# A change to a kernel

A Trainium2 kernel in Tile. Each change is traced through the code before it is run; then its result is given, and at the end why.

## The inputs

From the reference program:

~~~python
kernel_name = 'mk_xattn_ffn_d2_seqx_r8_12bbb5'
~~~

The reference program's inputs, by name, type and shape:

~~~text
x: float32 [4, 512, 128]
ctx_1024: float32 [4, 32, 128]
L0_xattn_ln_m_g: float32 [128]
L0_xattn_ln_m_b: float32 [128]
L0_xattn_ln_l_g: float32 [128]
L0_xattn_ln_l_b: float32 [128]
L0_xattn_Wq: float32 [128, 1024]
L0_xattn_Wkv: float32 [128, 2048]
L0_xattn_Wout: float32 [1024, 128]
L0_ffn_router_w: float32 [128, 8]
L0_ffn_router_b: float32 [8]
L0_ffn_w1: float32 [8, 128, 1024]
L0_ffn_w2: float32 [8, 512, 128]
L1_xattn_w_q: float32 [128, 128]
L1_xattn_w_kv: float32 [128, 16]
L1_xattn_w_concat: float32 [128, 128]
L1_ffn_Wr: float32 [128, 8]
L1_ffn_Wg: float32 [8, 128, 256]
L1_ffn_Wu: float32 [8, 128, 256]
L1_ffn_Wd: float32 [8, 256, 128]
~~~

## The kernel

This version passes the check below. Parts that the changes do not touch are left out, as marked.

~~~python
from contextlib import ExitStack
import numpy as np
import concourse.bass as bass
import concourse.tile as tile
from concourse import mybir
from concourse._compat import with_exitstack
F32 = mybir.dt.float32
F32R = mybir.dt.float32r
I32 = mybir.dt.int32
AF = mybir.ActivationFunctionType
ALU = mybir.AluOpType
AX = mybir.AxisListType
PSUM = bass.MemoryType.PSUM
DRAM = bass.MemoryType.DRAM
B, S, D = 4, 512, 128
# ... lines 16 to 21 stand in the diff
_C = {}
# ... lines 23 to 29 stand in the diff
C_N, C_A = _n, _C["sel"].start
def const_array():
    c = np.zeros((128, C_N), np.float32)
    p = np.arange(128)
    c[:, _C["id"]] = np.eye(128)
    c[:, _C["one"]] = 1.0
    c[:, _C["u"]] = p[:, None] < p[None, :]
    c[0, _C["e0"]] = 1.0
    c[64, _C["e64"]] = 1.0
    for h in range(4):
# ... lines 40 to 48 stand in the diff
    ctx, tc, x, ctx_in, lmg, lmb, llg, llb, Wq, Wkv, Wout, rw, rb, w1, w2,
    wq1, wkv1, wcat, Wr, Wg, Wu, Wd, cst_in, out,
):
    nc = tc.nc
    E = ctx.enter_context
    ET = mybir.EngineType
    pass
    one = E(tc.tile_pool(name="one", bufs=1))
    p2 = E(tc.tile_pool(name="p2", bufs=2))
    dr = E(tc.tile_pool(name="dr", bufs=1, space=DRAM))
    psS = E(tc.tile_pool(name="psS", bufs=3, space=PSUM))
    psC = E(tc.tile_pool(name="psC", bufs=2, space=PSUM))
    psV = E(tc.tile_pool(name="psV", bufs=1, space=PSUM))
    psM = E(tc.tile_pool(name="psM", bufs=2, space=PSUM))
# ... lines 63 to 65 left out
    def fbank():
        return bank(*fill[0])
    now = [0]
    todo = {}
    def at(hs, f, *args):
        assert hs >= now[0]
        todo.setdefault(hs, []).append((lambda: f(*args)) if args else f)
    def later(k, f, *args):
        at(now[0] + k, f, *args)
    def tick():
        q = todo.get(now[0], [])
        while q:
            q.pop(0)()
        todo.pop(now[0], None)
        now[0] += 1
    def drain():
        while todo:
            tick()
    def mm(out, lhsT, rhs, start=True, stop=True):
        return nc.tensor.matmul(out, lhsT, rhs, start=start, stop=stop)
    def mm3(out, lhs, rhs, start=True, stop=True, key=None):
        ins = mm(out, lhs[0], rhs[0], start, False)
        if key:
            held(ins, key)
        mm(out, lhs[0], rhs[1], False, False)
        mm(out, lhs[1], rhs[0], False, stop)
    def sub_hi(eng, lo, full, hi):
        eng.tensor_tensor(lo, full, hi.bitcast(F32), ALU.subtract)
    def dup(dst, src):
        nc.sync.dma_start(dst.bitcast(F32), src.bitcast(F32))
    mark = {}
    def held(ins, key):
        tc.add_manual_dep(
            ins.ins, mark[key].ins.name,
            mybir.DependencyInfo(mybir.DependencyClass.Sync, mybir.DependencyReason.DATA), reason="kept off the start",
        )
    def pin(ins):
        if "exp" in mark:
# ... lines 104 to 109 stand in the diff
            t = p2.tile([128, NT, 6], F32, name="ln_st", tag="ln_st")
            mv = p2.tile([128, NT, 2], F32, name="ln_mv", tag="ln_mv")
            for i in range(n):
                nc.vector.bn_stats(t[:, i, :], src[:, i, :])
            for i in range(n):
                nc.vector.bn_aggr(mv[:, i, :], t[:, i, :])
            ve = p2.tile([128, NT], F32, name="ln_ve", tag="ln_ve")
            if twice:
# ... lines 118 to 126 stand in the diff
                ins = nc.vector.tensor_scalar(
                    dst[:, i, :], src[:, i, :], mv[:, i, 0:1], rs[:, i : i + 1],
                    ALU.subtract, ALU.mult,
                )
                if i == 0:
                    pin(ins)
        return stats, apply
    def transposed(z):
        ps = fbank()
        for i in range(NT):
            nc.tensor.transpose(ps[:, i * 128 : (i + 1) * 128], z[:, i, :], ident)
        return ps
    xs = one.tile([128, B * NT, 128], F32, name="xs")
    cst = one.tile([128, C_A], F32, name="cst")
    def load_x(b):
        ld = nc.sync.dma_start(xs[:, b * NT : (b + 1) * NT, :], x[b].rearrange("(t p) d -> p t d", p=128))
        if b:
            held(ld, "third")
    cx = one.tile([128, NT, 128], F32, name="cx", tag="rec")[:, 0:1, :]
# ... lines 146 to 153 stand in the diff
    for i, p in enumerate((llg, llb, lmg, lmb)):
        (nc.sync if i < 2 else nc.gpsimd).dma_start(gb[:, i : i + 1], p.rearrange("(p o) -> p o", o=1))
    rws = one.tile([128, NE], F32, name="rws")
    rbs = one.tile([128, NE], F32, name="rbs")
    wrs = one.tile([128, NE], F32, name="wrs")
    wo = one.tile([128, 8, 128], F32, name="wo", tag="wo")
    selm = one.tile([128, 128], F32R, name="selm")
    wp = one.tile([128, 6144], F32R, name="wp", tag="wp")
    whi = wp[:, 0:3072].rearrange("p (i c) -> p i c", i=3)
# ... lines 163 to 165 left out
    big = one.tile([128, NS * 4096], F32R, name="big")
    stk = big.rearrange("p (s k i c) -> p s k i c", s=NS, k=4, i=2)
    RA, RB, LA, LB = ([stk[:, s, k] for s in range(NS)] for k in range(4))
    Ahi = one.tile([128, B, H, CK], F32R, name="Ahi")
    Alo = one.tile([128, B, H, CK], F32R, name="Alo")
    vcz = [one.tile([128, H, DH], F32, name=f"vcz{i}") for i in range(2)]
    vcd = dr.tile([B, CK, H, DH], F32, name="vcd")
    dens = [dr.tile([4, 512], F32, name=f"den{i}") for i in range(2)]
    with tc.tile_pool(name="raw", bufs=1) as raw:
# ... lines 175 to 178 left out
        nc.sync.dma_start(cst[:, 128:], cst_in[:, 128:C_A])
        for v in vcz:
            nc.gpsimd.memset(v, 0.0)
        def split_w(i, c, eng, key=None):
            ins = nc.scalar.copy(whi[:, i, c], wraw[:, i, c])
            if key:
                held(ins, key)
            sub_hi(eng, wlo[:, i, c], wraw[:, i, c], whi[:, i, c])
        lat, V, mcx = {}, {}, {}
        def prep_batch(b):
            z = one.tile([128, NT, 128], F32, name="lnz", tag="lnz")
            n1 = layer_norm(z, xs[:, b * NT : (b + 1) * NT, :], NT, True)
# ... lines 191 to 193 left out
            def ev():
                hi = p2.tile([128, 512], F32R, name="lathi", tag="lathi")
                lo = p2.tile([128, 512], F32R, name="latlo", tag="latlo")
                ins = nc.scalar.activation(hi, st["ps"], AF.Identity, bias=gb[:, 1:2], scale=gb[:, 0:1])
                mark.setdefault("lat", ins)
                st["lf"] = one.tile([128, 512], F32, name="latf", tag="latf")
                nc.vector.tensor_scalar(st["lf"], st["ps"], gb[:, 0:1], gb[:, 1:2], ALU.mult, ALU.add)
                lat[b] = (hi, lo)
            def lo_():
                hi, lo = lat[b]
                sub_hi(nc.vector, lo, st["lf"], hi)
            return [n1[0], n1[1], tr, ev, lo_]
        def proj_q(b, pr):
            s = (b * 8 + pr) % NS
            sl = slice(pr * 128, pr * 128 + 128)
            ra, rb_ = RA[s], RB[s]
            ps = bank(psM, "m")
            mm3(ps, (Wt[0][0][:, sl], Wt[0][1][:, sl]), lat[b])
            nc.scalar.copy(ra[0:64, 0, :], ps[0:64, :])
            ins = (nc.scalar.copy if b + pr else nc.vector.tensor_copy)(ra[64:128, 1, :], ps[64:128, :])
            mark.setdefault("proj", ins)
            dup(ra[64:128, 0, :], ra[0:64, 0, :])
            dup(ra[0:64, 1, :], ra[64:128, 1, :])
            def lo():
                sub_hi(nc.vector, rb_[0:64, 0, :], ps[0:64, :], ra[0:64, 0, :])
                sub_hi(nc.vector, rb_[64:128, 1, :], ps[64:128, :], ra[64:128, 1, :])
            later(1, lo)
        def proj_k(b, pr):
# ... lines 222 to 230 left out
            def lo():
# ... lines 232 to 234 left out
        def proj_v(b, g, hh):
# ... lines 236 to 240 left out
            for i in range(2):
                ts = slice((hh * 2 + i) * 128, (hh * 2 + i) * 128 + 128)
# ... lines 243 to 257 left out
        def prep_ctx():
            cn = raw.tile([128, 1, 128], F32, name="cn")
# ... lines 260 to 330 left out
        def coarse(b, pr):
# ... lines 332 to 344 left out
            def g1():
# ... lines 346 to 348 left out
                ins = nc.scalar.copy(mT, ps[0:8, 0:128])
# ... lines 350 to 359 left out
        acc, osb, P4, half, psvs = {}, {}, {}, {}, {}
        def s_tile(b, pr, i, kt):
# ... lines 362 to 367 left out
            P = pP.tile([128, 512], F32, name="P", tag="P")
            mark["exp"] = nc.scalar.activation(P, ps, AF.Exp, scale=DH ** -0.5)
            return P
        def ctx_tile(b, g):
# ... lines 372 to 377 left out
            P = p2.tile([128, 512], F32, name="P4", tag="P4")
# ... lines 379 to 385 left out
                a = pA.tile([128, 512], F32, name="acc", tag="acc")
# ... lines 387 to 415 left out
        def den(b, g):
# ... lines 417 to 419 left out
            r = one.tile([128, 512], F32, name="rec", tag="rec")
# ... lines 421 to 439 left out
            later(9, mul, 1)
        def outproj(b, g):
            ps = fbank()
            for t in range(NT):
                for pp in range(2):
                    o = osb[(b, g * 2 + pp)]
                    mm(ps[:, t * 128 : t * 128 + 128], o[:, t * 128 : t * 128 + 128], wo[:, g * 2 + pp, :],
                       pp == 0, pp == 1)
            xt = xs[:, b * NT : (b + 1) * NT, :].rearrange("p t d -> p (t d)")
            later(1, lambda: nc.vector.tensor_tensor(xt, ps, xt, ALU.add))
        c0, c1, v0, v1 = slice(0, 128), slice(128, 1024), slice(0, 256), slice(256, 1024)
# ... lines 451 to 465 left out
        drain()
        proj_q(0, 0)
        cfs[4]()
        sraw = one.tile([128, 512], F32, name="sraw", tag="rec")[:, 0 : C_N - C_A]
        held(nc.sync.dma_start(sraw, cst_in[:, C_A:]), "lat")
        for d, a in ((wo, Wout.rearrange("(p r) d -> r p d", r=128)), (rws, rw), (rbs, rb.partition_broadcast(128)), (wrs, Wr)):
            held(nc.sync.dma_start(d, a), "lat")
        cs = {k: sraw[:, v.start - C_A : v.stop - C_A] for k, v in _C.items() if v.start >= C_A}
        def stacks(k):
            cp = nc.scalar.copy if k else nc.vector.tensor_copy
            fs = (
                cp(stk[0:64, k, 3, 1, :], bc(cs["e0"][0:64], [64, 512])),
                cp(stk[64:65, k, 3, 0, :], bc(cs["e64"][64:65], [1, 512])),
                nc.scalar.copy(stk[0:64, k, 1, 1, :], bc(cs["e64"][0:64], [64, 512])),
            )
            for f in fs:
                if k:
                    held(f, "proj")
        stacks(0)
        fs = coarse(0, 0)
        for f in fs[:-2] + ctx_max(0, 0, 4) + fs[-2:]:
            f()
        drain()
        cfs[5]()
        cfs[6]()
        c1, c2 = slice(128, 256), slice(256, 1024)
# ... lines 492 to 496 left out
        nc.vector.tensor_copy(selm, cs["sel"])
        for i in (1, 0):
            split_w(i, c2, nc.gpsimd, "proj")
        cfs[7](range(1, B))
        for k in range(1, NS):
            stacks(k)
        prep_vctx(cpar)
    pO = E(tc.tile_pool(name="pO", bufs=4))
    pP = E(tc.tile_pool(name="pP", bufs=10))
# ... lines 506 to 534 stand in the diff
                for t in range(NT):
                    mm(ps[:, t * NE : t * NE + NE], st["zT"][:, t * 128 : t * 128 + 128], self.w)
                i = self.bs.index(b) * NT
                dst = self.lg[:, i : i + NT, :]
                pl = ps[:, 0 : NT * NE].rearrange("p (t e) -> p t e", e=NE)
                if self.bias is None:
                    nc.vector.tensor_copy(dst, pl)
                else:
                    nc.vector.tensor_tensor(dst, pl, bc(self.bias[:, None, :], [128, NT, NE]), ALU.add)
            return [s, a, tr, lg]
        def top(self, src):
            n = self.n
            desc = bc(cst[:, None, _C["desc"]], [128, n, NE])
            m = sm.tile([128, n, 1], F32, name="mx", tag="mx", bufs=2)
            nc.vector.tensor_reduce(m[:, :, 0], src, AX.X, ALU.max)
            q = sm.tile([128, n, NE], F32, name="q", tag="q", bufs=2)
            nc.vector.tensor_tensor(q, src, bc(m, [128, n, NE]), ALU.is_equal)
            nc.vector.tensor_tensor(q, q, desc, ALU.mult)
            k = sm.tile([128, n, 1], F32, name="k", tag="k", bufs=2)
            nc.vector.tensor_reduce(k[:, :, 0], q, AX.X, ALU.max)
            O = sm.tile([128, n, NE], F32, name="O", tag="O", bufs=2)
            nc.vector.tensor_tensor(O, q, bc(k, [128, n, NE]), ALU.is_equal)
            return m, O
        def choose(self):
            n, lg = self.n, self.lg
            m1, O1 = self.top(lg)
            self.Os = [O1]
            if self.topk == 1:
                ex = sm.tile([128, n, NE], F32, name="ex", tag="q", bufs=2)
                nc.vector.tensor_tensor(ex, lg, bc(m1, [128, n, NE]), ALU.subtract)
                nc.scalar.activation(ex, ex, AF.Exp)
                self.ex = ex
                self.Ot = O1
            else:
                l2 = sm.tile([128, n, NE], F32, name="l2", tag="l2")
                nc.vector.scalar_tensor_tensor(l2, O1, -3.0e38, lg, ALU.mult, ALU.add)
                m2, O2 = self.top(l2)
                self.Os.append(O2)
                d = sm.tile([128, n], F32, name="dl", tag="dl")
                nc.vector.tensor_tensor(d, m2[:, :, 0], m1[:, :, 0], ALU.subtract)
                nc.scalar.activation(d, d, AF.Exp)
                self.ex = d
# ... lines 577 to 597 stand in the diff
                s = sm.tile([128, n], F32, name="ws", tag="ws")
                nc.vector.tensor_reduce(s, self.ex, AX.X, ALU.add)
                w = one.tile([128, n], F32, name=f"w{self.key}")
                nc.vector.reciprocal(w, s)
                self.wts = [w]
            else:
                s = sm.tile([128, n], F32, name="ws", tag="ws")
                nc.vector.tensor_scalar(s, self.ex, 1.0, None, ALU.add)
                wa = one.tile([128, n], F32, name=f"wa{self.key}")
                wb = one.tile([128, n], F32, name=f"wb{self.key}")
                nc.vector.reciprocal(wa, s)
                nc.vector.tensor_tensor(wb, wa, self.ex, ALU.mult)
# ... lines 610 to 663 stand in the diff
        def regs():
            _, v = nc.values_load_multi_w_load_instructions(
                r.ti[0:1, :], engines=[mybir.EngineType.PE], min_val=0, max_val=NE - 1,
                skip_runtime_bounds_check_because="the expert number is clamped to 0..7 where it is computed",
# ... lines 668 to 685 stand in the diff
            ps = bank(psM, "m")
            nc.tensor.transpose(ps[:, 0:128], xt[j // LD][:, j % LD, :], ident)
            xx = p2.tile([128, 4, 128], F32R, name="xx", tag="P4")
            xh, xl = xx[:, 0], xx[:, 1]
            nc.scalar.copy(xh, ps[:, 0:128])
            sub_hi(nc.vector, xl, ps[:, 0:128], xh)
            xT[j] = (xh, xl)
        def Hs(j):
            if j >= r.ntl:
                return
            e, xx = es[j], xT.pop(j)
            h = [bank(psS, "s") for _ in range(nch // 2)]
            for c, ps in enumerate(h):
# ... lines 699 to 701 left out
            th = pP.tile([128, 512], F32, name="th", tag="P")[:, 0:F]
            nc.scalar.activation(th, a, AF.Tanh, scale=0.5)
            nc.vector.scalar_tensor_tensor(th, th, 1.0, a, ALU.add, ALU.mult)
            nc.vector.scalar_tensor_tensor(th, th, 0.5, g, ALU.mult, ALU.mult)
            act[j] = th
        def T(j):
            if not 0 <= j < r.ntl:
# ... lines 709 to 712 left out
                nc.tensor.transpose(ps[:, c * 128 : c * 128 + 128], th[:, c * 128 : c * 128 + 128], ident)
            aTs[j] = aT = pP.tile([128, 512], F32, name="aT", tag="P")[:, 0:F]
            nc.scalar.copy(aT, ps[:, 0:F])
        def Y(j):
            if not 0 <= j < r.ntl:
                return
            aT = aTs.pop(j)
            py = bank(psV, "v")
            for c in range(nch):
# ... lines 722 to 755 stand in the diff
    m16 = bc(cst[:, _C["m16"]][:, :, None], [128, H, CK])
    def prep_l1():
# ... lines 758 to 764 stand in the diff
            nc.sync.dma_start(st["wk"], wkv1)
            nc.sync.dma_start(st["wc"], wcat)
        def b_():
            ps = fbank()
            nc.tensor.transpose(ps[:, 0:128], st["cx"], ident)
            nc.tensor.transpose(ps[:, 128:256], st["wq"], ident)
            st["cT"] = one.tile([128, 512], F32, name="cT1", tag="rec")
            nc.scalar.copy(st["cT"][:, 0:256], ps[:, 0:256])
            wt = st["cT"][:, 256:512].rearrange("p (i h c) -> p i h c", i=2, c=8)
            for i in range(2):
                nc.vector.tensor_copy(wt[:, i], bc(st["wk"][:, None, i * 8 : i * 8 + 8], [128, 16, 8]))
        def c():
            ps = fbank()
            for i in range(2):
                mm(ps[:, i * 128 : i * 128 + 128], st["cT"][:, 256 + i * 128 : 384 + i * 128], st["cT"][:, 0:128])
            kv = one.tile([128, 512], F32, name="kv1", tag="latf")[:, 0:256]
            nc.scalar.copy(kv, ps[:, 0:256])
            st["kv"] = kv.rearrange("p (a b k) -> p a b k", a=2, b=B)
        fs += [a, None, b_, None, c, None]
        def d(b, i):
            bd = pA.tile([128, H, CK], F32, name="bd", tag="acc")
            nc.vector.tensor_tensor(bd, bc(st["kv"][:, i, b, None, :], [128, H, CK]), m16, ALU.mult)
            st[("bd", i, b)] = bd
        def e(b):
            ps = fbank()
            mm(ps, st["cT"][:, 128:256], st[("bd", 0, b)].rearrange("p h k -> p (h k)"))
            nc.scalar.copy(Mh[:, b], ps)
            sub_hi(nc.vector, Ml[:, b], ps, Mh[:, b])
        def f(b):
            ps = fbank()
            bd = st[("bd", 1, b)]
            for j in range(4):
                mm(ps[:, j * 128 : j * 128 + 128], bd[:, j * 4 : j * 4 + 4, :].rearrange("p h k -> p (h k)"), st["wc"])
            nc.scalar.copy(VW[b], ps)
        for b in range(B):
            fs += [lambda b=b: d(b, 0), lambda b=b: d(b, 1), lambda b=b: e(b), lambda b=b: f(b)]
        return fs
    def attn1_prep(b):
        st = {}
        z = pA.tile([128, NT, 128], F32, name="z1", tag="acc")
        s, a = layer_norm(z, xs[:, b * NT : (b + 1) * NT, :], NT)
        def tr():
            st["ps"] = transposed(z)
            zh = p2.tile([128, 512], F32R, name="zh", tag="lathi")
            nc.scalar.copy(zh, st["ps"])
            zl = p2.tile([128, 512], F32R, name="zl", tag="latlo")
# ... lines 811 to 813 left out
    def attn1_tile(st, b, t):
        ts = slice(t * 128, t * 128 + 128)
        q = {}
        def s():
            q["s"] = fbank()
            mm3(q["s"], (st["z"][0][:, ts], st["z"][1][:, ts]), (Mh[:, b], Ml[:, b]))
        def mx():
            s3 = q["s"].rearrange("p (h k) -> p h k", k=CK)
            q["m"] = sm.tile([128, H, 1], F32, name="mx1", tag="mx1", bufs=2)
            nc.vector.tensor_reduce(q["m"][:, :, 0], s3, AX.X, ALU.max)
            q["P"] = pA.tile([128, H, CK], F32, name="P1", tag="acc")
            nc.vector.tensor_tensor(q["P"], s3, bc(q["m"], [128, H, CK]), ALU.subtract)
            nc.scalar.activation(q["P"], q["P"], AF.Exp, scale=8.0 ** -0.5)
        def su():
            d = sm.tile([128, H, 1], F32, name="sm1", tag="sm1", bufs=2)
            nc.vector.tensor_reduce(d[:, :, 0], q["P"], AX.X, ALU.add)
            rc = sm.tile([128, H, 1], F32, name="rc1", tag="rc1", bufs=2)
            nc.vector.reciprocal(rc, d)
            nc.gpsimd.tensor_tensor(q["P"], q["P"], bc(rc, [128, H, CK]), ALU.mult)
        def tr():
# ... lines 834 to 837 left out
            q["T"] = pA.tile([128, 512], F32, name="PT", tag="acc")
            nc.scalar.copy(q["T"], ps)
        def o():
# ... lines 841 to 843 left out
            xt = xs[:, b * NT + t, :]
# ... lines 845 to 869 left out
    def gu_load():
        v = [p2.tile([128, NT, 256], F32, name=f"gu{i}", tag="V").rearrange("p a c -> p (a c)") for i in range(2)]
        v.append(one.tile([128, 8, 128], F32, name="gu2", tag="wo").rearrange("p a c -> p (a c)"))
        r = [p2.tile([128, 512], F32, name=f"gu{i}", tag="R") for i in (3, 4)]
        we["g"] = [v[e // 2][:, e % 2 * 512 : e % 2 * 512 + 512] for e in range(6)] + r
        for e in range(NE):
            nc.scalar.dma_start(we["g"][e][:, 0:256], Wg[e])
            nc.scalar.dma_start(we["g"][e][:, 256:512], Wu[e])
# ... lines 878 to 880 left out
    def wcol(n, o):
        return lambda e, c: big[:, bass.ds(e * n + o + c * 512, 512)]
    def wdn(n, o):
        return lambda e, c: we["t"][:, bass.ds(e * n + o + c * 128, 128)]
# ... lines 885 to 892 left out
    drain()
    r0 = [Route(f"0{i}", bs, rws, rbs, 1) for i, bs in enumerate(GROUPS)]
    def run_at(h, fs, step=1):
        for i, f in enumerate(fs):
            if f is not None:
                at(h + i * step, f)
        return h + len(fs) * step
    def at_list(h, ks, fs):
        for k, f in zip(ks, fs):
            at(h + k, f)
    pend = []
    base = now[0]
    def slot(u):
        cur, nx, nx2, pv, pv2 = U(u), U(u + 1), U(u + 2), U(u - 1), U(u - 2)
        h0 = base + u * 16
        if pv2:
            at(h0 + 4, outproj, *pv2)
        if pv:
            at(h0 + 8, den, *pv)
        if u == 0:
            for i, pr in enumerate((1, 2, 3)):
                at(h0 + i * 3, proj_q, 0, pr)
                at(h0 + i * 3 + 1, proj_k, 0, pr)
                for k, f in enumerate(coarse(0, pr)):
                    at(h0 + 3 + k // 4 if i == 0 else h0 + 3 + i * 4 + k // 2, f)
            at(h0 + 5, proj_v, 0, 1, 0)
            at(h0 + 14, proj_v, 0, 1, 1)
        elif nx:
            b, g = nx
            at(h0 + 0, proj_q, b, g * 2 + 1)
            at(h0 + 1, proj_k, b, g * 2 + 1)
            for h, f in zip((0, 1, 2, 2, 3, 3, 4, 5, 5, 6), coarse(b, g * 2)):
                at(h0 + h, f)
            for h, f in zip((6, 7, 8, 9, 9, 10, 11, 12, 12, 13), coarse(b, g * 2 + 1)):
                at(h0 + h, f)
            at(h0 + 3, proj_v, b, g, 0)
            at(h0 + 14, proj_v, b, g, 1)
            if g == 0:
                at(h0 + 6, load_vcz, b)
        if nx2:
            b, g = nx2
            if g == 3 and b + 1 < B:
                at(h0 + 8, load_x, b + 1)
            if g == 0:
                for h, f in zip((0, 5, 6, 7, 8), prep_batch(b)):
                    at(h0 + h, f)
                for h, f in zip((11, 13, 14, 15), ctx_max(b)):
# ... lines 940 to 962 stand in the diff
            at(h0, space)
            for e in range(6):
                at(h0 + e, w1_load, e)
            for e in range(4):
                at(h0 + 3 + e * 3, w1_split, e, nc.vector)
            at(h0 + 6, w1_load, 6)
            at(h0 + 9, w1_load, 7)
            at(h0 + 12, w2_load, 0)
            at(h0 + 14, w2_load, 2)
        b, g = units[u]
        for n in range(8):
# ... lines 974 to 978 left out
            pend.append((b, pr, kt, Ps))
            tick()
            if len(pend) > 1:
                av(*pend.pop(0))
            tick()
    while pend:
        av(*pend.pop(0))
    fill[0] = (psC, "c")
    mark.pop("exp")
    h = now[0]
    at(h, den, *units[15])
    at(h + 3, outproj, *units[14])
    at(h + 11, outproj, *units[15])
    for e in range(4, 8):
        w1_split(e, nc.vector)
# ... lines 994 to 1007 stand in the diff
                for k, f in attn1_tile(st, b, t):
# ... lines 1009 to 1053 stand in the diff
    "L0_ffn_w2", "L1_xattn_w_q", "L1_xattn_w_kv", "L1_xattn_w_concat", "L1_ffn_Wr", "L1_ffn_Wg",
    "L1_ffn_Wu", "L1_ffn_Wd",
]
def kernel(**inputs):
    import concourse.bacc as _bacc
    from concourse.bass_utils import run_bass_kernel_spmd as _run
    nc = _bacc.Bacc("TRN2", target_bir_lowering=False, num_devices=1)
    arrays, args = {}, []
    for name in _INS:
        a = np.ascontiguousarray(inputs[name])
        arrays[f"in_{name}_dram"] = a
        args.append(nc.dram_tensor(f"in_{name}_dram", a.shape, mybir.dt.from_np(a.dtype), kind="ExternalInput").ap())
    c = const_array()
    arrays["in_const_dram"] = c
    args.append(nc.dram_tensor("in_const_dram", c.shape, F32, kind="ExternalInput").ap())
    args.append(nc.dram_tensor("out_0_dram", (B, S, D), F32, kind="ExternalOutput").ap())
# ... lines 1070 to 1073 left out
~~~

## The check

Each version is built for the chip and then run in the instruction-level simulator with its race detector on. The run must end, and the outputs must be finite and agree with the reference within bounds. A version can fail by a data race, a semaphore race, a deadlock, NaN or inf, wrong values, a read of memory that it has not written, or a refusal by the build. The simulator fills memory that was never written with NaN and refuses most reads of bytes that still belong to an earlier tile. Tile gives a tile its slot at its first write; tiles of one tag take their slots in the order in which the code first writes them, while other ready work may be reordered; a deadlock over slots is found when the kernel is built.

## Change 1, to the kernel above

~~~diff
--- before.py
+++ after.py
@@ -16,6 +16,7 @@
 H, DH = 16, 64
 CK = 32
 NT = S // 128
+AHEAD = 6
 NE = 8
 EPS = 1e-5
 GROUPS = ((0, 1), (2, 3))
@@ -23,7 +24,7 @@
 _n = 0
 for _k, _w in (
     ("id", 128), ("one", 128), ("u", 128),
-    ("m16", 16), ("desc", 8), ("tri", 64), ("s128", 20), ("j", 48), ("sel", 128), ("e0", 1), ("e64", 1),
+    ("m16", 16), ("desc", 8), ("tri", 64), ("s128", 20), ("j", 128), ("tok", 24), ("slot", 40), ("sel", 128), ("e0", 1), ("e64", 1),
 ):
     _C[_k] = slice(_n, _n + _w)
     _n += _w
@@ -40,9 +41,11 @@
         c[64 + h, _C["sel"].start + h * CK : _C["sel"].start + (h + 1) * CK] = 1.0
     c[:, _C["m16"]] = (p[:, None] // 8) == np.arange(16)[None]
     c[:, _C["desc"]] = NE - np.arange(NE)
-    c[:, _C["tri"]] = (np.arange(NE)[None, :] <= np.arange(NE)[:, None]).reshape(1, 64)
+    c[:, _C["tri"]] = 128 * (np.arange(NE)[None, :] < np.arange(NE)[:, None]).reshape(1, 64)
     c[:, _C["s128"]] = 128 * np.arange(20)
-    c[:, _C["j"]] = np.arange(48)
+    c[:, _C["j"]] = np.arange(128)
+    c[:, _C["tok"]] = p[:, None] + 128 * np.arange(24) + 1
+    c[:, _C["slot"]] = p[:, None] + 128 * np.arange(40) + 1
     return c
 @with_exitstack
 def tile_block(
@@ -104,6 +107,16 @@
             held(ins, "exp")
     def bc(ap, shape):
         return ap.to_broadcast(shape)
+    def rsqrt(v, n):
+        y = p2.tile([128, NT], F32, name="ln_rs", tag="ln_rs")[:, :n]
+        t = p2.tile([128, NT], F32, name="ln_t", tag="ln_t")[:, :n]
+        nc.vector.tensor_copy(t, v.bitcast(I32))
+        nc.vector.tensor_scalar(y.bitcast(I32), t, -0.5, 1597463007.0, ALU.mult, ALU.add)
+        for _ in range(4):
+            nc.vector.scalar_tensor_tensor(t, y, -0.5, y, ALU.mult, ALU.mult)
+            nc.vector.tensor_tensor(t, t, v, ALU.mult)
+            nc.vector.scalar_tensor_tensor(y, t, 1.5, y, ALU.add, ALU.mult)
+        return y
     def layer_norm(dst, src, n, twice=False):
         st = {}
         def stats():
@@ -118,9 +131,7 @@
                 nc.vector.tensor_scalar(ve[:, :n], mv[:, :n, 1], 1.0 + EPS, EPS * EPS, ALU.mult, ALU.add)
             else:
                 nc.vector.tensor_scalar(ve[:, :n], mv[:, :n, 1], EPS, None, ALU.add)
-            rs = p2.tile([128, NT], F32, name="ln_rs", tag="ln_rs")
-            nc.gpsimd.tensor_tensor(rs[:, :n], ve[:, :n], nhalf[:, :n], ALU.pow)
-            st["mv"], st["rs"] = mv, rs
+            st["mv"], st["rs"] = mv, rsqrt(ve[:, :n], n)
         def apply():
             mv, rs = st["mv"], st["rs"]
             for i in range(n):
@@ -146,8 +157,6 @@
     load_x(0)
     nc.scalar.dma_start(cx[:, 0, :], ctx_in.rearrange("b k d -> (b k) d"))
     nc.sync.dma_start(cst[:, 0:128], cst_in[:, 0:128])
-    nhalf = one.tile([128, 4], F32, name="nhalf")
-    nc.gpsimd.memset(nhalf, -0.5)
     ident, ones = cst[:, _C["id"]], cst[:, _C["one"]]
     ones32 = ones[:, 0:32]
     gb = one.tile([128, 4], F32, name="gb")
@@ -506,29 +515,28 @@
     pA = E(tc.tile_pool(name="pA", bufs=6))
     sm = E(tc.tile_pool(name="sm", bufs=1))
     bufs, scat = {}, {}
-    def mkbuf(key, ntl):
-        xd = dr.tile([ntl * 128, 128], F32, name=f"xd{key}")
-        yd = dr.tile([ntl * 128, 128], F32, name=f"yd{key}")
-        zero = one.tile([128, 512], F32, name="zero", tag="rec")[:, 0:128]
-        held(nc.gpsimd.memset(zero, 0.0), "coarse")
-        nc.sync.dma_start(xd.rearrange("(j p) d -> p j d", p=128), bc(zero[:, None, :], [128, ntl, 128]))
-        bufs[key], scat[key] = (xd, yd), []
+    bufs, scat = {}, {}
     class Route:
         def __init__(self, key, bs, w, bias, topk):
             self.key, self.bs, self.w, self.bias, self.topk = key, bs, w, bias, topk
             self.n = len(bs) * NT
             self.ntl = self.n * topk + NE - 1
-            self.z = {}
-            self.ready = False
+            self.N = self.n * 128
+            bufs[key] = (
+                dr.tile([self.N, 128], F32, name=f"zd{key}"),
+                dr.tile([topk * self.N + self.ntl * 128, 128], F32, name=f"yd{key}"),
+            )
+            scat[key] = []
             self.lg = sm.tile([128, self.n, NE], F32, name=f"lg{key}", tag="lg", bufs=2)
         def logits(self, b):
-            z = sm.tile([128, NT, 128], F32, name="zr", tag="zr", bufs=2)
-            self.z[b] = z
+            z = one.tile([128, NT, 128], F32, name="zr", tag="lnz")
             s, a = layer_norm(z, xs[:, b * NT : (b + 1) * NT, :], NT)
             st = {}
             def tr():
+                i = self.bs.index(b) * 512
+                nc.sync.dma_start(bufs[self.key][0][i : i + 512, :].rearrange("(t p) d -> p t d", p=128), z)
                 ps = transposed(z)
-                st["zT"] = pP.tile([128, 512], F32, name="zT", tag="P")
+                st["zT"] = pA.tile([128, 512], F32, name="zT", tag="acc")
                 nc.scalar.copy(st["zT"], ps)
             def lg():
                 ps = fbank()
@@ -577,21 +585,15 @@
                 self.Ot = sm.tile([128, n, NE], F32, name="Ot", tag="Ot")
                 nc.vector.tensor_tensor(self.Ot, O1, O2, ALU.add)
         def counts(self):
-            n, cur, k = self.n, self.Ot, 1
-            while k < n:
-                nxt = sm.tile([128, n, NE], F32, name="C", tag="C", bufs=2)
-                nc.vector.tensor_copy(nxt[:, 0:k, :], cur[:, 0:k, :])
-                nc.vector.tensor_tensor(nxt[:, k:n, :], cur[:, k:n, :], cur[:, 0 : n - k, :], ALU.add)
-                cur, k = nxt, k * 2
-            ex = sm.tile([128, n, NE], F32, name="Cx", tag="Cx")
-            nc.vector.tensor_tensor(ex, cur, self.Ot, ALU.subtract)
-            ps = fbank()
-            fl = lambda a: a.rearrange("p t e -> p (t e)")
-            mm(ps[:, 0 : n * NE], cst[:, _C["u"]], fl(self.Ot), True, False)
-            mm(ps[:, 0 : n * NE], ones, fl(ex), False, True)
-            mm(ps[:, n * NE : n * NE + NE], ones, cur[:, n - 1, :])
-            self.ps = sm.tile([128, (n + 1) * NE], F32, name="cn", tag="cn")
-            nc.scalar.copy(self.ps, ps[:, 0 : (n + 1) * NE])
+            n = self.n
+            self.ps = ps = fbank()
+            O = self.Ot.rearrange("p t e -> p (t e)")
+            N = n * NE
+            mm(ps[:, 0:N], cst[:, _C["u"]], O, True, False)
+            for k in range(1, n):
+                mm(ps[:, k * NE : N], ones, O[:, 0 : N - k * NE], False, k == n - 1)
+            for k in range(n):
+                mm(ps[:, N : N + NE], ones, O[:, k * NE : k * NE + NE], k == 0, k == n - 1)
         def weights(self):
             n = self.n
             if self.topk == 1:
@@ -610,54 +612,75 @@
                 self.wts = [wa, wb]
         def places(self):
             n, ntl, ps = self.n, self.ntl, self.ps
-            cnt = sm.tile([128, NE, 1], F32, name="cnt", tag="cnt")
-            nc.vector.tensor_copy(cnt[:, :, 0], ps[:, n * NE : n * NE + NE])
             g = sm.tile([128, NE, n], F32, name="g", tag="l2")
             s128 = cst[:, None, _C["s128"]][:, :, 0:n]
+            cnt = ps[:, n * NE : n * NE + NE][:, :, None]
             nc.vector.tensor_tensor(g, bc(cnt, [128, NE, n]), bc(s128, [128, NE, n]), ALU.is_gt)
             nt = sm.tile([128, 1, NE], F32, name="nt", tag="nt")
             nc.vector.tensor_reduce(nt[:, 0, :], g, AX.X, ALU.add)
             g2 = sm.tile([128, NE, NE], F32, name="g2", tag="g2")
             tri = cst[:, _C["tri"]].rearrange("p (a b) -> p a b", b=NE)
             nc.vector.tensor_tensor(g2, bc(nt, [128, NE, NE]), tri, ALU.mult)
-            end = sm.tile([128, 1, NE], F32, name="end", tag="end")
-            nc.vector.tensor_reduce(end[:, 0, :], g2, AX.X, ALU.add)
             base = sm.tile([128, 1, NE], F32, name="base", tag="base")
-            nc.vector.tensor_tensor(base, end, nt, ALU.subtract)
-            nc.vector.tensor_scalar(base, base, 128.0, None, ALU.mult)
+            nc.vector.tensor_reduce(base[:, 0, :], g2, AX.X, ALU.add)
             rk = sm.tile([128, n, NE], F32, name="rk", tag="Cx")
             pr = ps[:, 0 : n * NE].rearrange("p (t e) -> p t e", e=NE)
             nc.vector.tensor_tensor(rk, pr, bc(base, [128, n, NE]), ALU.add)
             self.pos = []
-            for i, O in enumerate(self.Os):
+            for O in self.Os:
                 w = sm.tile([128, n, NE], F32, name="pw", tag="q", bufs=2)
                 nc.vector.tensor_tensor(w, rk, O, ALU.mult)
-                pf = sm.tile([128, n], F32, name="pf", tag="pf")
-                nc.vector.tensor_reduce(pf, w, AX.X, ALU.add)
-                pi = one.tile([128, n], I32, name=f"pos{self.key}{i}")
-                nc.vector.tensor_copy(pi, pf)
-                self.pos.append(pi)
-            te = pP.tile([128, 512], F32, name="te", tag="P")[0:1, 0 : ntl * NE].rearrange("p (j e) -> p j e", e=NE)
-            jj = cst[0:1, _C["j"]][:, 0:ntl, None]
-            nc.vector.tensor_tensor(te, bc(end[0:1], [1, ntl, NE]), bc(jj, [1, ntl, NE]), ALU.is_le)
+                pf = sm.tile([128, n, 1], F32, name="pf", tag="pf", bufs=2)
+                nc.vector.tensor_reduce(pf[:, :, 0], w, AX.X, ALU.add)
+                hi = sm.tile([128, n, 1], F32, name="hi", tag="hi", bufs=2)
+                nc.vector.tensor_scalar(hi, pf, 1.0 / 128, -0.498046875, ALU.mult, ALU.add)
+                nc.vector.tensor_scalar(hi, hi, 12582912.0, -12582912.0, ALU.add, ALU.add)
+                nc.vector.scalar_tensor_tensor(pf, hi, -128.0, pf, ALU.mult, ALU.add)
+                self.pos.append((hi, pf))
+            end = sm.tile([128, 1, NE], F32, name="end", tag="end")
+            nc.vector.scalar_tensor_tensor(end, nt, 128.0, base, ALU.mult, ALU.add)
+            te = pA.tile([128, 512], F32, name="te", tag="acc")[0:1, 0 : ntl * NE].rearrange("p (j e) -> p j e", e=NE)
+            jj = cst[0:1, _C["slot"]][:, 0:ntl, None]
+            nc.vector.tensor_tensor(te, bc(end[0:1], [1, ntl, NE]), bc(jj, [1, ntl, NE]), ALU.is_lt)
             tf = sm.tile([1, ntl], F32, name="tf", tag="tf")
             nc.vector.tensor_reduce(tf, te, AX.X, ALU.add)
             self.ti = one.tile([1, ntl], I32, name=f"ti{self.key}")
             nc.vector.tensor_scalar(self.ti, tf, float(NE - 1), None, ALU.min)
-        def scatter(self, t):
-            key = self.key
-            for pi in self.pos:
-                ins = nc.gpsimd.indirect_dma_start(
-                    out=bufs[key][0], out_offset=bass.IndirectOffsetOnAxis(ap=pi[:, t : t + 1], axis=0),
-                    in_=self.z[self.bs[t // NT]][:, t % NT, :], in_offset=None,
-                ).ins
-                tc.declare_no_dep(ins, group=key, reason="no two scatters of a group write the same row")
-                tc.add_to_no_dep_group(key, ins)
-                scat[key].append(ins)
-            if t == self.n - 1:
-                self.ready = True
+        def invert(self):
+            n, ntl, N = self.n, self.ntl, self.N
+            st = {}
+            def chunk(k, c):
+                hi, lo = self.pos[k]
+                ts = slice(c * NT, c * NT + NT)
+                if k + c == 0:
+                    st["ps"] = fbank()
+                T = sm.tile([128, NT, ntl], F32, name="T", tag="T", bufs=2)
+                nc.vector.tensor_tensor(T, bc(hi[:, ts], [128, NT, ntl]), bc(cst[:, None, _C["j"]][:, :, 0:ntl], [128, NT, ntl]), ALU.is_equal)
+                tok = cst[:, _C["tok"]][:, k * n + c * NT : k * n + c * NT + NT, None]
+                nc.vector.tensor_tensor(T, T, bc(tok, [128, NT, ntl]), ALU.mult)
+                Q = sm.tile([128, NT, 128], F32, name="Q", tag="Q")
+                nc.vector.tensor_tensor(Q, bc(lo[:, ts], [128, NT, 128]), bc(cst[:, None, _C["j"]], [128, NT, 128]), ALU.is_equal)
+                for t in range(NT):
+                    mm(st["ps"][:, 0:ntl], Q[:, t, :], T[:, t, :], k + c + t == 0,
+                       k == self.topk - 1 and c * NT + t == n - 1)
+            def ids():
+                v = sm.tile([128, ntl], F32, name="v", tag="iv")
+                nc.vector.tensor_copy(v, st["ps"][:, 0:ntl])
+                m = sm.tile([128, ntl], F32, name="m", tag="im")
+                nc.vector.tensor_scalar(m, v, 0.0, None, ALU.is_equal)
+                nc.vector.scalar_tensor_tensor(m, cst[:, _C["slot"]][:, 0:ntl], float(self.topk * N), m, ALU.add, ALU.mult)
+                nc.vector.scalar_tensor_tensor(m, v, -1.0, m, ALU.add, ALU.add)
+                self.dst = one.tile([128, ntl], I32, name=f"dst{self.key}")
+                nc.vector.tensor_copy(self.dst, m)
+                if self.topk == 2:
+                    nc.vector.tensor_scalar(m, v, float(N), float(-N), ALU.is_gt, ALU.mult)
+                    nc.vector.tensor_tensor(v, v, m, ALU.add)
+                nc.vector.tensor_scalar(v, v, -1.0, 0.0, ALU.add, ALU.max)
+                self.src = one.tile([128, ntl], I32, name=f"src{self.key}")
+                nc.vector.tensor_copy(self.src, v)
+            return [lambda k=k, c=c: chunk(k, c) for k in range(self.topk) for c in range(len(self.bs))] + [ids]
     def ffn(r, wh, wl, wd, nch):
-        xd, yd = bufs[r.key]
+        zd, yd = bufs[r.key]
         LD = 4
         F = nch * 128
         es, xt, xT, act, aTs = [], {}, {}, {}, {}
@@ -668,18 +691,13 @@
             )
             es.extend(v)
         def load(j):
-            if j < r.ntl and j % LD == 0:
-                m = min(LD, r.ntl - j)
-                xt[j // LD] = t = pP.tile([128, LD, 128], F32, name="xt", tag="P")
-                ld = nc.sync.dma_start(
-                    t[:, 0:m, :], xd[j * 128 : (j + m) * 128, :].rearrange("(j p) d -> p j d", p=128)
-                ).ins
-                for ins in scat[r.key]:
-                    tc.add_manual_dep(
-                        ld, ins.name,
-                        mybir.DependencyInfo(mybir.DependencyClass.Sync, mybir.DependencyReason.DATA),
-                        reason="a tile's rows may come from any of the scatters",
-                    )
+            if j < r.ntl:
+                if j % LD == 0:
+                    xt[j // LD] = pP.tile([128, LD, 128], F32, name="xt", tag="P")
+                nc.gpsimd.indirect_dma_start(
+                    out=xt[j // LD][:, j % LD, :], out_offset=None, in_=zd,
+                    in_offset=bass.IndirectOffsetOnAxis(ap=r.src[:, j : j + 1], axis=0),
+                )
         def X(j):
             if j >= r.ntl:
                 return
@@ -722,34 +740,46 @@
                 mm(py[:, 0:128], aT[:, c * 128 : c * 128 + 128], wd(es[j], c), c == 0, c == nch - 1)
             y = pO.tile([128, 512], F32, name="y", tag="osb")[:, 0:128]
             nc.scalar.copy(y, py[:, 0:128])
-            nc.sync.dma_start(yd[j * 128 : j * 128 + 128, :], y)
+            ins = nc.gpsimd.indirect_dma_start(
+                out=yd, out_offset=bass.IndirectOffsetOnAxis(ap=r.dst[:, j : j + 1], axis=0), in_=y, in_offset=None,
+            ).ins
+            tc.declare_no_dep(ins, group=r.key, reason="every slot has a row of its own")
+            tc.add_to_no_dep_group(r.key, ins)
+            scat[r.key].append(ins)
         def step(j):
             if j == 0:
-                load(0)
-                load(4)
+                for i in range(AHEAD):
+                    load(i)
                 regs()
                 X(0)
                 X(1)
-            load(j + 8)
+            load(j + AHEAD)
             Hs(j)
             T(j - 1)
             X(j + 2)
             Y(j - 2)
         return [lambda j=j: step(j) for j in range(r.ntl + 2)]
-    ygs = {}
-    def combine(r, b, t):
-        i = r.bs.index(b) * NT + t
-        xt = xs[:, b * NT + t, :]
-        for k, (pi, w) in enumerate(zip(r.pos, r.wts)):
-            if t == 0:
-                ygs[k] = pA.tile([128, NT, 128], F32, name="yg", tag="acc")
-            yg = ygs[k][:, t, :]
-            nc.gpsimd.indirect_dma_start(
-                out=yg, out_offset=None, in_=bufs[r.key][1],
-                in_offset=bass.IndirectOffsetOnAxis(ap=pi[:, i : i + 1], axis=0),
-            )
-            later(3, lambda yg=yg, w=w: nc.vector.scalar_tensor_tensor(
-                xt, yg, w[:, i : i + 1], xt, ALU.mult, ALU.add))
+    def combine(r, b):
+        i = r.bs.index(b) * NT
+        yg = []
+        def load():
+            for k in range(r.topk):
+                yg.append(pA.tile([128, NT, 128], F32, name="yg", tag="acc"))
+                ld = nc.sync.dma_start(
+                    yg[k], bufs[r.key][1][k * r.N + i * 128 : k * r.N + i * 128 + 512, :].rearrange("(t p) d -> p t d", p=128)
+                ).ins
+                for ins in scat[r.key]:
+                    tc.add_manual_dep(
+                        ld, ins.name,
+                        mybir.DependencyInfo(mybir.DependencyClass.Sync, mybir.DependencyReason.DATA),
+                        reason="a token's rows may come from any of the scatters",
+                    )
+        def add():
+            for t in range(NT):
+                xt = xs[:, b * NT + t, :]
+                for y, w in zip(yg, r.wts):
+                    nc.vector.scalar_tensor_tensor(xt, y[:, t, :], w[:, i + t : i + t + 1], xt, ALU.mult, ALU.add)
+        return [load, add]
     Mh = Ahi.rearrange("p b h k -> p b (h k)")
     Ml = Alo.rearrange("p b h k -> p b (h k)")
     VW = [vcz[b // 2][:, (b % 2) * 8 : (b % 2) * 8 + 8, :].rearrange("p a c -> p (a c)") for b in range(B)]
@@ -758,7 +788,7 @@
         st = {}
         fs = []
         def a():
-            t = one.tile([128, NT, 128], F32, name="l1in", tag="lnz")
+            t = one.tile([128, 8, 128], F32, name="l1in", tag="wo")
             st["cx"], st["wq"], st["wc"], st["wk"] = t[:, 0], t[:, 1], t[:, 2], t[:, 3, 0:16]
             nc.sync.dma_start(st["cx"], ctx_in.rearrange("b k d -> (b k) d"))
             nc.sync.dma_start(st["wq"], wq1)
@@ -940,23 +970,17 @@
                     at(h0 + h, f)
             at(h0 + 10, proj_q, b, g * 2)
             at(h0 + 12, proj_k, b, g * 2)
-    def route_tail(r, h, gap):
-        h = run_at(h, [r.choose, r.counts, r.weights, None, r.places, None], 1)
-        for t in range(r.n):
-            at(h + t * gap, r.scatter, t)
-        return h + r.n * gap
+    def route_tail(r, h, gap=1):
+        return run_at(h, [r.choose, r.counts, r.weights, None, r.places] + r.invert(), gap)
     for u in range(len(units)):
         slot(u)
         h0 = base + u * 16
-        if 1 <= u <= 4:
-            i = (u - 1) // 2
-            at(h0 + 13, mkbuf, f"{(u - 1) % 2}{i}", (1 + (u - 1) % 2) * len(GROUPS[i]) * NT + NE - 1)
         if u == 8:
             at_list(h0, (0, 5, 6, 8), r0[0].logits(0))
         if u == 11:
             at_list(h0, (0, 5, 6, 8), r0[0].logits(1))
         if u == 12:
-            route_tail(r0[0], h0 + 2, 4)
+            route_tail(r0[0], h0 + 2, 2)
         if u == 14:
             at_list(h0 + 8, (0, 5, 6, 8), r0[1].logits(2))
         if u == 15:
@@ -994,14 +1018,11 @@
         if e % 2:
             w2_load(e - 1)
     at(h + 14, wd_load)
-    at(h + 30, gu_load)
-    def start(fs, h):
-        return run_at(h, [f for f in fs], 1)
-    def second(i, h):
+    def second(i):
+        h = now[0]
         r = Route(f"1{i}", GROUPS[i], wrs, None, 2)
         for b in r.bs:
-            for t in range(NT):
-                at(h + t, combine, r0[i], b, t)
+            run_at(h, combine(r0[i], b), 3)
             st, fs = attn1_prep(b)
             run_at(h + 7, fs)
             for t in range(NT):
@@ -1009,45 +1030,36 @@
                     at(h + 11 + t * 2 + k, f)
             run_at(h + 24, r.logits(b))
             h += 9
-        return r, h + 20
-    def run(steps, k):
+        route_tail(r, h + 20, 1)
+        drain()
+        return r
+    def run(steps):
         for f in steps:
             f()
-            for _ in range(k):
-                tick()
-    h = run_at(now[0] + 14, r0[1].logits(3))
-    hr = route_tail(r0[1], h, 1)
-    run_at(now[0] + 1, prep_l1())
+            tick()
+        drain()
+    def finish(r):
+        for b in r.bs:
+            run_at(now[0], combine(r, b) + [lambda b=b: nc.sync.dma_start(
+                out[b].rearrange("(t p) d -> p t d", p=128), xs[:, b * NT : (b + 1) * NT, :])], 3)
+        drain()
     W0 = (wcol(2048, 0), wcol(2048, 1024), wdn(512, 0), 4)
     W1 = (wcol(1024, 0), wcol(1024, 512), wdn(256, 4096), 2)
-    run(ffn(r0[0], *W0), 2)
-    assert hr <= now[0], (hr, now)
-    ra, h = second(0, now[0])
-    hr = route_tail(ra, h, 1)
-    run(ffn(r0[1], *W0), 2)
+    drain()
+    route_tail(r0[1], run_at(now[0], r0[1].logits(3)))
+    run_at(now[0] + 1, prep_l1())
+    drain()
+    gu_load()
+    run(ffn(r0[0], *W0))
+    ra = second(0)
+    run(ffn(r0[1], *W0))
     for e in range(NE):
         gu_split(e)
-    rb_, h = second(1, now[0])
-    while now[0] < hr:
-        tick()
-    hr = route_tail(rb_, h, 1)
-    run(ffn(ra, *W1), 1)
-    while now[0] < hr:
-        tick()
-    def finish(r, b, h):
-        for t in range(NT):
-            at(h + t, combine, r, b, t)
-        at(h + NT + 3, lambda: nc.sync.dma_start(
-            out[b].rearrange("(t p) d -> p t d", p=128), xs[:, b * NT : (b + 1) * NT, :]))
-        return h + NT
-    h = now[0]
-    for b in GROUPS[0]:
-        h = finish(ra, b, h)
-    run(ffn(rb_, *W1), 1)
-    h = now[0]
-    for b in GROUPS[1]:
-        h = finish(rb_, b, h)
-    drain()
+    rb_ = second(1)
+    run(ffn(ra, *W1))
+    finish(ra)
+    run(ffn(rb_, *W1))
+    finish(rb_)
 _INS = [
     "x", "ctx_1024", "L0_xattn_ln_m_g", "L0_xattn_ln_m_b", "L0_xattn_ln_l_g", "L0_xattn_ln_l_b",
     "L0_xattn_Wq", "L0_xattn_Wkv", "L0_xattn_Wout", "L0_ffn_router_w", "L0_ffn_router_b", "L0_ffn_w1",
~~~

### Trace

1. The hunks in order.
- Constants: `AHEAD = 6`; "j" grows to 128 columns, "tok" (24) and "slot" (40) are added before "sel", so `cst` widens; "tri" becomes 128 times a strict triangle.
- `rsqrt` on VectorE (tags ln_rs, ln_t in p2) replaces the GpSimd `pow`; `nhalf` goes.
- `mkbuf` goes; Route makes DRAM `zd` [N,128] and `yd` [topk*N+ntl*128,128].
- `logits`: `z` moves to tag lnz (bufs=1), a DMA stores it to `zd`, `zT` moves to tag acc.
- `counts`: matmuls only, `self.ps` stays in a `fbank()`.
- `places`: reads PSUM directly, makes `hi`/`pf`, `te` on tag acc.
- `invert`: tags T, Q, iv, im, a `fbank()`, index tiles `src`, `dst`.
- `ffn`: gather from `zd`, scatter to `yd`; `combine` loads `yd` plainly.
- `l1in` moves to tag wo; the schedule tail is rewritten with `drain()`.

2. `rsqrt`. `t` gets the bits of `v` as a float, and `-0.5*t + 1597463007` is written as int32: the usual seed. Each trip forms -0.5·y²·v, then (t+1.5)·y. Four Newton trips from a 3.5% seed reach fp32 accuracy. `bn_aggr` and `ve[:, :n]` write `v` first. The `y` tile lives until `apply`, the same lifetime the old `rs` had on ln_rs.

3. `counts`, n=8, N=64. The first matmul writes columns 0:64 with start set. Trips k=1..7 add `ones` times O[:, 0:64-8k] into columns 8k:64, the sum over earlier tiles. The second group starts at columns 64:72 with `k == 0`. The Trainium skill, "PSUM — Partial Sum Buffer", states that a start clears bits over the bank, not data, and that matmuls complete in program order. Group one has issued all its matmuls by then, so its data survives. Columns 0:72 fit a bank.

4. PSUM operands in `places`. `bc(cnt)` with `s128`, and `pr` with `base`: one PSUM tensor input each, which is the limit. Both ranges were written in step 3.

5. How long `self.ps` holds a bank. With gap 2 at u=12: choose h0+2, counts h0+4, places h0+10, chunks h0+12 and h0+14, ids h0+16. In between, `outproj` (h0+4), `coarse`, `proj_v`, `den` may take fbanks. The initial `fill` and `bank` are left out, so the pool is unknown. If it has 2 slots, one is held and the other rotates; each printed user's reader follows within a tick or so (`later(1, ...)`). The readers in `places` need `Ot`, `Os` and sm tags, plus an acc slot for `te`, which comes after the last PSUM read (`rk`). No cycle shows in the printed lines, but PSUM slack is thinner. Left as possible.

6. Floor of pf/128. pf=0: -0.498 rounds to 0. pf=127: 0.9922-0.4980=0.494 rounds to 0. pf=128: 0.502 rounds to 1. The add of 12582912 then its negative rounds to an integer if fp32 rounding occurs between the two ops; the ALU is fp32 per slice. `pf` becomes the remainder. Tags hi and pf have bufs=2 and topk is at most 2, so both pairs live until `invert`.

7. Ranges. `base[a]` = 128·Σ_{b<a} nt[b]. Tiles number at most n·topk+7 = ntl (15 or 23), so hi ≤ ntl-1. `s128[0:8]` counts up to 1024 tokens per expert, the most possible. "slot" on partition 0 is 128j+1; `end < 128j+1` means end ≤ 128j, the old test. "tok" index reaches 1·8+4+4=16 ≤ 24; "slot" and "j" cover 23.

8. `invert`. ps[slot row, tile] = Σ_p Q·T gives tok = kN + t·128 + p + 1 for the one owner, 0 if empty. Start is on `k + c + t == 0`; stop on k=topk-1, c·4+t=7. Between chunks other matmuls go to other tiles, hence other banks. Filled slot: dst = v-1 in 0..topk·N-1. Empty slot: (slot+topk·N)-1 = topk·N+128j+p, below topk·N+ntl·128. All distinct. src: v>N loses N, minus 1, clamped at 0, within `zd`.

9. Who writes `zd`? Each `tr()` stores 512 rows; both batches cover N=1024 before `route_tail`. The gather reads the whole `zd` AP, which Tile tracks against the stores. r0[1].logits(2) has its `lg` at h0+16 of u=14, run during u=15; logits(3) follows after the drain.

10. `yd`. Every token/k row is hit by one scatter; `combine.load` reads only rows k·N+i·128..+512, all token rows. The manual edges cover `scat[r.key]`, full because `run` finishes before `second` or `finish`. Scatters among themselves are declared independent with disjoint rows, the idiom moved from the removed `scatter`. The read of `y` stays ordered after its `scalar.copy` only if the no-dep group exempts members alone, as in the old use.

11. Tag lnz, one slot. `prep_batch(3)` runs when U(u+2)=(3,0), u=10; logits(0) at u=8, logits(1) at u=11; `prep_batch(2)` at u=6. Each `z` is written at h0+5, read at h0+6. The `tile()` call precedes the write, but slots go at first write. In `second`, applies are at h+25 and h+34, each read one tick later. No overlap.

12. Tag wo, one slot. `wo` is last read by `outproj` at h+11, drained. `l1in` is written in `a`; `wc` is last read in f(3), drained before `gu_load()` writes gu2. gu2 then waits only on earlier work. `gu_split` runs after `ffn(r0[1])`; gu tiles on V, R, wo are held through `second(0)`, which uses none of those tags in printed lines. `gu_split` is left out; it came after `ffn(r0[1])` in the old order too, and its last `big` readers precede it.

13. Tag P in `ffn`, 10 slots. Step 0 loads 0..6: two xt tiles. Step 2 opens xt2 (j=8) after X(3) was issued at step 1. Live: at most 3 xt, 2 th, 2 aT. Last trip ntl=23: xt5 holds j=20..22, and X reads only those columns.

14. Tag acc, 6 slots, in `second`. yg (topk 1) h..h+3 and h+9..h+12; z1 near h+8; P1 and PT from h+11 for two batches staggered by 9; zT newly added at h+26 and h+35, read one tick later. The attn1 tick offsets are left out; the old code held yg longer. In `finish`, 4 yg are live, read at +3.

15. Space. `cst` grows 144 columns (576 B); Q 2048 B, T 2×368 B, small tags; zr (2×2048 B), C, cn go. About neutral.

16. Weighing. No certain fault appears. Possible ones, in order: a slot deadlock at build from the long-held fbanks of step 5; a race report on the indirect scatter to `yd`; a builder refusal of the int32-output seed. The riskiest new access is the load of `yd` after the scatters, closed by `tc.add_manual_dep(ld, ins.name, ...)` over `scat[r.key]`. A pass is the forecast.

Verdict before the run: it passes the check (chance of passing: 62 in 100).

### Result

The version passed the check.

## Why change 1 passed

A near version deadlocked:

~~~text
DeadlockException: Deadlock detected!
Tile l1in_5436 (needed by I-5437, InstDMACopy from kernel.py::793) is waiting for a slot of tag 'wo' of pool 'one' (bufs=1); all of that tag's slots are held by gu2_5384.
If the tiles on a line above must be live at the same time, raise bufs= for their tag or give some of them another tag.
  line 1082, in kernel: with tile.TileContext(nc) as tc:
~~~

From that version to this one:

~~~diff
--- before.py
+++ after.py
@@ -1019,5 +1019,4 @@
             w2_load(e - 1)
     at(h + 14, wd_load)
-    at(h + 30, gu_load)
     def second(i):
         h = now[0]
@@ -1051,4 +1050,5 @@
     run_at(now[0] + 1, prep_l1())
     drain()
+    gu_load()
     run(ffn(r0[0], *W0))
     ra = second(0)
~~~

The tightest place was tag `wo` in pool `one`, which has bufs=1. The change moves `l1in` onto it, so `wo`, `l1in` and `gu2` share one slot.

The deciding rule comes from the checker's description and the message: tiles of one tag take the slot in the order the code first writes them, and a holder keeps it until its last access. This version calls `gu_load()` after the `drain()` that follows `run_at(now[0] + 1, prep_l1())`. Every reader of `l1in` is therefore traced before `gu2` is written.

The near version kept `at(h + 30, gu_load)`. The `drain()` before `route_tail(r0[1], ...)` ran it, so `gu2` was written first. That matches the message: `l1in_5436` waits for tag 'wo', held by `gu2_5384`.

The message does not give the rest of the cycle, and `gu_split` is not printed. It is likely the reader of `gu2`, and it is traced after `ffn(r0[1])`. That call needs `r.src`, whose `counts` bank follows `b_`'s `fbank()` in tag order, and `b_` reads `l1in`.

The original kernel also had `at(h + 30, gu_load)`, but `l1in` was on tag `lnz` there. The deadlock was found at build, so no program reached a chip. This version on a chip: not run.

The trace in hindsight. Step 12 decided it: it ordered `wo`, `l1in` and `gu2` on the single slot and closed with the drain before `gu_load()`. Step 16 ranked the `yd` load as riskiest and omitted tag `wo`, where the near version broke.

Steps resting on left-out lines or guesses: 5 (`fill`, `bank`), 10 (scope of the no-dep group), 11 (`U`, `units`), 12 (`gu_split`), 14 (attention tick offsets).

The pass settles, for the build and simulator only, the fbank deadlock doubt, the race doubt on the `yd` scatter, and the refusal doubt on the int32 seed.

To carry over. When a tile moves onto a bufs=1 tag, or a `drain()` is added to a tick schedule, list that tag's tiles in first-write order. Check that each holder's last reader does not depend on the next tile.
